# A change to a kernel

A Trainium2 kernel in raw Bass. Each change is traced through the code before it is run; then its result is given, and at the end why.

## The kernel

This version passes the check below. Parts that the changes do not touch are left out, as marked.

~~~python
from contextlib import ExitStack
import concourse.bass as bass
from concourse import mybir
F32 = mybir.dt.float32
F16 = mybir.dt.float16
BF16 = mybir.dt.bfloat16
F8 = mybir.dt.float8e4
I32 = mybir.dt.int32
U32 = mybir.dt.uint32
ALU = mybir.AluOpType
ACT = mybir.ActivationFunctionType
AX = mybir.AxisListType
P = 128
MAGIC = 12582912.0
UP = 256.0
UP2 = UP * UP
HUP = 64.0
OFF16 = 1024.0
EPS = 1e-5
def flamingo_gated_two_layers(
    nc, x, ctx, g_xattn, g_ffn, gamma, gate_w, up_w, down_w, gate_scale, up_scale, down_scale,
    Wq, bq, Wkv, bkv, Wp, bp, Wr, br, w1, b1, w2, b2, Wp1, bp1, Wp2, bp2, out,
):
    NB, S, D = x.shape
    KC = D // P
    T = NB * S
    F = gate_w.shape[1]
    FT = F // P
    HA = 8
    NJ = HA // 2
    H = 16
    HD = D // H
    NPAIR = H // 2
    E, _, I = w1.shape
    IT = I // P
    TOPK = 3
    assert S == P and T == 1024 and D == 256
    C_B1, C_GS, C_US = 0, E * IT, E * IT + FT
    C_BV = C_US + FT
    C_BP1 = C_BV + KC
    NV = C_BP1 + 1
    with ExitStack() as stack:
        def sb(name, shape, dt=F32):
            return stack.enter_context(nc.sbuf_tensor(name, shape, dt))
        def view(region, offset, shape, dt=F32):
            n = 1
            for size in shape[1:]:
                n *= size
            per = 2 if dt in (F16, BF16) else 1 if dt == F8 else 4
            flat = region[:, offset // 4:(offset + n * per) // 4]
            flat = flat if dt == F32 else flat.bitcast(dt)
            names = " ".join(f"d{i}" for i in range(len(shape) - 1))
            return flat.rearrange(f"p ({names}) -> p {names}", **{f"d{i}": v for i, v in enumerate(shape[1:])})
        def sem(name):
            return stack.enter_context(nc.semaphore(name))
        slot = [stack.enter_context(nc.psum_tensor(f"slot{i}", [P, 1024], F32)) for i in range(2)]
        tbank = [stack.enter_context(nc.psum_tensor(f"tbank{i}", [P, 512], F32)) for i in range(2)]
        obank = stack.enter_context(nc.psum_tensor("obank", [P, 512], F32))
        mbank = stack.enter_context(nc.psum_tensor("mbank", [P, 512], F32))
        scratch = sb("scratch", [P, 9600])
# ... lines 61 to 90 left out
        WQ, WK, WV, WP = (slice(i * D, (i + 1) * D) for i in range(4))
        NF = 2 * KC * F + FT * D
# ... lines 93 to 99 left out
        identf = sb("identf", [P, P])
        identh = sb("identh", [P, P], F16)
        identb = sb("identb", [P, P], BF16)
        onesf = sb("onesf", [P, P])
        pid = sb("pid", [P, 1], I32)
        bits = sb("bits", [P, 2], I32)
        odd = sb("odd", [P, 1])
        low5 = sb("low5", [P, 1])
        hmask = sb("hmask", [P, 2])
        psel = sb("psel", [P, 2])
        sel = sb("sel", [P, 2, P], BF16)
        ones_half = sb("ones_half", [P, 2, 32])
        neg_half = sb("neg_half", [P, NB])
        iota_i = sb("iota_i", [P, E], I32)
        iota_e = sb("iota_e", [P, E])
# ... lines 115 to 124 left out
        kT = view(kT_flat, 0, [P, NPAIR, T], BF16)
# ... lines 126 to 132 left out
        st6 = sb("st6", [P, 6])
        mv = sb("mv", [P, 4, 2])
        ve = sb("ve", [P, 4])
        rstd = sb("rstd", [P, 4])
        xn = [sb(f"xn{k}", [P, D]) for k in range(4)]
        csb = sb("csb", [P, D])
        qh = sb("qh", [P, 2, D], F16)
        ql = sb("ql", [P, 2, D], F16)
        kh = sb("kh", [P, D], F16)
        kl = sb("kl", [P, D], F16)
        vT = sb("vT", [P, KC, 2, P])
        msb = sb("msb", [P, 2, P])
        mT = sb("mT", [P, 2 * P], BF16)
        pA = view(stage, 0, [P, NJ, 2, KC, D])
# ... lines 147 to 157 left out
        qf = sb("qf", [P, D])
        qam = sb("qam", [P, H])
        qsc = sb("qsc", [P, H])
        qsn = sb("qsn", [P, H])
        qrs = sb("qrs", [P, H])
        qst = sb("qst", [P, H, 64], BF16)
        qT = sb("qT", [P, NPAIR, P], BF16)
        nmx = sb("nmx", [P, H])
        nb = sb("nb", [P, H])
        sm = sb("sm", [P, H])
        rsm = sb("rsm", [P, H])
        NE = 4
        ex_flat = sb("ex_flat", [P, NE * T])
        ex = view(ex_flat, 0, [P, NE, T])
        p16 = sb("p16", [P, NE, T], F16)
        pT = sb("pT", [P, 2, NB, P], BF16)
        on = sb("on", [P, D])
        oh = sb("oh", [P, KC, P], F16)
        ol = sb("ol", [P, KC, P], F16)
        wrh = sb("wrh", [P, KC, E], F16)
        wrl = sb("wrl", [P, KC, E], F16)
# ... lines 179 to 192 left out
        wq_ = sb("wq_", [P, NB, E])
        rw = sb("rw", [P, NB, 2 * E])
        cnt = sb("cnt", [P, E])
        we = sb("we", [P, E])
        coef = sb("coef", [P, NB, E])
        coef_s = sb("coef_s", [P, NB, E])
        cT = sb("cT", [E, T])
        acc = view(scratch, 0, [P, NB, D])
        w1f = [view(wattn_flat, 0, [P, KC, I]), view(kT_flat, 0, [P, KC, I])]
        w2f = [view(cs_flat, 0, [P, IT, D]), view(kT_flat, KC * I * 4, [P, IT, D])]
        WB = KC * I * 2
        w1h = [view(scratch, 16384 + i * WB, [P, KC, I], F16) for i in range(2)]
        w1l = [view(scratch, 16384 + (2 + i) * WB, [P, KC, I], F16) for i in range(2)]
        w2h = [view(scratch, 16384 + (4 + i) * WB, [P, IT, D], F16) for i in range(2)]
        w2l = [view(scratch, 16384 + (6 + i) * WB, [P, IT, D], F16) for i in range(2)]
        TW = 512
        NTH = T // TW
# ... lines 210 to 223 left out
        consts_dve = sem("consts_dve")
# ... lines 225 to 246 left out
        high_ready = {k: sem(f"high_ready_{k}") for k in ("ffn", "q", "out", "moe")}
        low_ready = {k: sem(f"low_ready_{k}") for k in ("ffn", "q", "out", "moe")}
        ctx_copied = sem("ctx_copied")
        ctx_turned = sem("ctx_turned")
        vT_ready = sem("vT_ready")
        qk_split = sem("qk_split")
        smax_filled = sem("smax_filled")
        max_ready = sem("max_ready")
        max_turned = sem("max_turned")
        mT_ready = sem("mT_ready")
        sexp_filled = sem("sexp_filled")
        pA_ready = sem("pA_ready")
        uz_filled = sem("uz_filled")
# ... lines 260 to 269 left out
        qT_ready = sem("qT_ready")
# ... lines 271 to 273 left out
        bias_ready = sem("bias_ready")
        exp_ready = sem("exp_ready")
        p_rounded = sem("p_rounded")
# ... lines 277 to 305 left out
        pool_waited = sem("pool_waited")
        act_waited = sem("act_waited")
        bias_placed = sem("bias_placed")
        Y_CREDIT = 2 * NB
        HF_BUFS = 4
        BY_DVE = (7, 15)
        NU = 2 * NJ
        FU = FT // 2
        EARLY = {4: ("smax", 1), 5: ("smax", 3), 6: ("smax", 5), 7: ("smax", 7),
                 9: ("sexp", 1), 10: ("sexp", 3), 11: ("sexp", 5), 12: ("sexp", 7)}
        LATE = {0: ("ffn", 0), 1: ("ffn", 1), 2: ("ffn", 2),
                3: ("smax", 0), 4: ("smax", 2), 5: ("smax", 4), 6: ("smax", 6),
                8: ("sexp", 0), 9: ("sexp", 2), 10: ("sexp", 4), 11: ("sexp", 6)}
        def unit(table, s, has_a, has_b):
            kind, k = table.get(s, (None, 0))
            return (kind, k) if (kind == "ffn" and has_b or kind in ("smax", "sexp") and has_a) else (None, 0)
        def moved(b, h):
            if h in BY_DVE:
                return pT_by_dve, len(BY_DVE) * b + sorted(BY_DVE).index(h) + 1
            rest = [i for i in range(H) if i not in BY_DVE]
            return pT_by_act, len(rest) * b + rest.index(h) + 1
        mb16 = mbank[:, :].bitcast(BF16).rearrange("p (c t) -> p c t", t=P)
        th16 = [t[:, :].bitcast(F16).rearrange("p (c t) -> p c t", t=P) for t in tbank]
        tb16 = [t[:, :].bitcast(BF16).rearrange("p (c t) -> p c t", t=P) for t in tbank]
        pbank, xbank = tbank
        pb16 = th16[0]
        sb16 = [t[:, :].bitcast(BF16).rearrange("p (n c t) -> p n c t", n=2, t=P) for t in slot]
        NSMALL = 18
        NCONST = 5
        block = stack.enter_context(nc.Block())
        @block.sync
        def _(sp):
# ... lines 338 to 364 left out
            for dst, src in small:
                sp.dma_start(dst, src).then_inc(in_small, 16)
            sp.dma_start(wffn[:, 0:KC * F].rearrange("p (k f) -> p k f", k=KC),
                         gate_w.rearrange("(k p) n -> p k n", p=P)).then_inc(in_ffn, 16)
# ... lines 369 to 372 left out
            def load_expert(e, par):
                sp.dma_start(w1f[par][:, :, :],
                             w1[e, :, :].rearrange("(k p) n -> p k n", p=P)).then_inc(in_w[par], 16)
                sp.dma_start(w2f[par][:, :, :],
                             w2[e, :, :].rearrange("(t p) n -> p t n", p=P)).then_inc(in_w[par], 16)
# ... lines 378 to 391 left out
        def _(pool):
            def sync(ins):
                ins.then_inc(consts_pool, 1)
                sync.n += 1
                pool.wait_ge(consts_pool, sync.n)
            sync.n = 0
            sync(nc.gpsimd.memset(identf[:, :], 0.0))
# ... lines 399 to 402 left out
            sync(nc.gpsimd.memset(neg_half[:, :], -0.5))
            assert sync.n == NCONST
            def root(n, k):
                pool.wait_ge(var_ready[k], n + 1)
                nc.gpsimd.tensor_tensor(rstd[:, k:k + 1], ve[:, k:k + 1], neg_half[:, 0:1],
                                        ALU.pow).then_inc(rstd_ready[k], 1)
            def round_probs(b, h):
                pool.wait_ge(exp_ready, H * b + h + 1)
                pool.sem_inc(pool_waited, 1)
                nc.gpsimd.tensor_scalar(p16[:, h % NE, :], ex[:, h % NE, :], 255.0, OFF16,
                                        ALU.mult, ALU.add).then_inc(p_rounded, 1)
            def body(b, first, has_a, has_b):
                for s in range(H):
                    if s == 0:
                        pool.wait_ge(qsc_ready, b + 1)
                    pool.wait_ge(negmax_ready, H * b + s + 1)
                    nc.gpsimd.tensor_tensor(nb[:, s:s + 1], nmx[:, s:s + 1], qsc[:, s:s + 1],
                                            ALU.mult).then_inc(bias_ready, 1)
                    if s >= 1:
                        round_probs(b, s - 1)
                    elif not first:
                        round_probs(b - 1, H - 1)
                    if s == 0 and has_a:
                        root(b + 2, 0)
                    if s == 4 and has_b:
                        root(b + 1, 2)
                    if s == 9 and not first:
                        root(b - 1, 3)
                    if s == 13 and has_a:
                        root(b + 2, 1)
            for n, k in ((0, 0), (0, 1), (0, 2), (1, 0), (1, 1)):
                root(n, k)
            body(0, True, True, True)
            with pool.Fori(1, NB - 2) as b:
                body(b, False, True, True)
            body(NB - 2, False, False, True)
            body(NB - 1, False, False, False)
            round_probs(NB - 1, H - 1)
            root(NB - 1, 3)
            with pool.Fori(0, E // 2) as e2:
                for par in range(2):
                    pool.wait_ge(in_w[par], 32 * e2 + 32)
                    pool.wait_ge(y_filled, NB * (2 * e2 + par) + NB)
                    pool.sem_inc(pool_waited, 1)
                    for wf, wh_, wl_ in ((w1f[par], w1h[par], w1l[par]), (w2f[par], w2h[par], w2l[par])):
                        nc.gpsimd.tensor_scalar(wh_[:, :, :], wf[:, :, :], UP, 0.0, ALU.mult, ALU.add)
# ... lines 449 to 451 left out
                    nc.gpsimd.tensor_tensor(w2l[par][:, :, :], w2f[par][:, :, :], w2h[par][:, :, :],
                                            ALU.subtract).then_inc(w_split[par], 1)
        @block.tensor
        def _(pe):
            mm = nc.tensor.matmul
            def split_mm(dst, a, al, w, wl_, extra=()):
                n = len(a)
                last = None
                for k in range(n):
                    for lhs, rhs in ((a[k], w[k]), (a[k], wl_[k]), (al[k], w[k])):
                        first = k == 0 and lhs is a[0] and rhs is w[0]
                        last = mm(dst, lhs, rhs, start=first, stop=(k == n - 1 and lhs is al[k]))
                return last
            pe.wait_ge(consts_pool, NCONST)
            pe.wait_ge(consts_dve, 1)
            pe.wait_ge(in_small, 16 * NSMALL)
            nc.tensor.transpose(mbank[:, 0:NV], rows[0:NV, :], identf[0:NV, 0:NV]).then_inc(vecs_turned, 1)
            pe.wait_ge(in_x, 32)
            for u in range(2):
# ... lines 471 to 512 left out
            pe.wait_ge(vecs_ready, 1)
            def turn(src, done):
                for k in range(KC):
                    last = nc.tensor.transpose(mbank[:, k * P:(k + 1) * P], src[:, k * P:(k + 1) * P], identf[:, :])
                last.then_inc(done, 1)
            def turn_ctx(n):
                pe.wait_ge(ctx_copied, n + 1)
                turn(csb, ctx_turned)
            def scores_max(n, u):
                j, par = u // 2, u % 2
                if u == 0:
                    pe.wait_ge(qk_split, n + 1)
                    if not isinstance(n, int) or n > 0:
                        pe.wait_ge(ffn_read, FU * n)
                else:
                    pe.wait_ge(max_ready, NU * n + u)
                r = slice(32 * j, 32 * j + 32)
                for t in range(2):
                    last = mm(xbank[:, t * 256:t * 256 + 256], qh[r, par, t * P:(t + 1) * P], kh[r, :],
                              start=True, stop=True)
                last.then_inc(smax_filled, 1)
            def turn_max(n):
                pe.wait_ge(max_ready, NU * n + NU)
                pe.wait_ge(vT_ready, n + 1)
                for t in range(2):
                    last = nc.tensor.transpose(mbank[:, t * P:(t + 1) * P], msb[:, t, :], identf[:, :])
                last.then_inc(max_turned, 1)
            def scores_exp(n, u):
                j, par = u // 2, u % 2
                if u == 0:
                    pe.wait_ge(mT_ready, n + 1)
                else:
                    pe.wait_ge(pA_ready, NU * n + u)
                r = slice(32 * j, 32 * j + 32)
                for t in range(2):
                    dst = xbank[:, t * 256:t * 256 + 256]
                    key = slice(t * P, (t + 1) * P)
                    mm(dst, kh[r, key], qh[r, par, :], start=True, stop=False)
                    mm(dst, kh[r, key], ql[r, par, :], start=False, stop=False)
                    mm(dst, kl[r, key], qh[r, par, :], start=False, stop=False)
                    last = mm(dst, sel[r, par, :], mT[r, :], start=False, stop=True)
                last.then_inc(sexp_filled, 1)
            def values_a(n):
                for what in range(2):
                    for par in range(2):
                        for t in range(2):
                            for j in range(NJ):
                                if what == 0 and par == 0 and t == 0:
                                    pe.wait_ge(pA_ready, NU * n + 2 * j + 2)
                                lhs = vT[:, t, par, 32 * j:32 * j + 32] if what == 0 else ones_half[:, par, :]
                                last = mm(mbank[32 * j:32 * j + 32, what * D:(what + 1) * D], lhs,
                                          pA[:, j, par, t, :], start=(par == 0 and t == 0),
                                          stop=(par == 1 and t == 1))
                last.then_inc(uz_filled, 1)
            def turn_x(n, k, kind):
                pe.wait_ge(xn_ready[k], n + 1)
                turn(xn[k], turned[kind])
# ... lines 570 to 582 left out
            def ffn_down(n):
                pe.wait_ge(fuse_ready, n + 1)
                for i in range(FT):
                    for part in (fh, fl):
                        last = mm(mbank[:, 0:D], part[:, i, :], wd[:, i, :],
                                  start=(i == 0 and part is fh), stop=(i == FT - 1 and part is fl))
                last.then_inc(down_filled, 1)
            def queries(n):
                pe.wait_ge(low_ready["q"], n + 1)
                split_mm(mbank[:, 0:D], [xqh[:, k, :] for k in range(KC)], [xql[:, k, :] for k in range(KC)],
                         [wah[:, k, WQ] for k in range(KC)], [wal[:, k, WQ] for k in range(KC)]).then_inc(q_filled, 1)
            def turn_q(n, half):
                if half == 0:
                    pe.wait_ge(q_stacked, n + 1)
                for c in range(half * NPAIR // 2, (half + 1) * NPAIR // 2):
                    last = nc.tensor.transpose(mb16[:, c, :],
                                               qst[:, 2 * c:2 * c + 2, :].rearrange("p a b -> p (a b)"), identb[:, :])
                last.then_inc(q_turned, 1)
            def scores(b, s, first):
                if s % (H // 2) == 0:
                    pe.wait_ge(qT_ready, 2 * b + s // (H // 2) + 1)
                if s >= 2:
                    pe.wait_ge(exp_ready, H * b + s - 1)
                elif not first:
                    pe.wait_ge(exp_ready, H * (b - 1) + H + s - 1)
                r = slice(64 * (s % 2), 64 * (s % 2) + 64)
                for t in range(2):
                    last = mm(slot[s % 2][:, t * 512:(t + 1) * 512], qT[r, s // 2, :],
                              kT[r, s // 2, t * 512:(t + 1) * 512], start=True, stop=True)
                last.then_inc(att_filled, 1)
            def turn_probs(b, h, first):
                pe.wait_ge(p_rounded, H * b + h + 1)
                if h >= 1:
                    pe.wait_ge(*moved(b, h - 1))
                elif not first:
                    pe.wait_ge(*moved(b - 1, H - 1))
                for c in range(NB):
                    last = nc.tensor.transpose(pb16[:, c, :], p16[:, h % NE, c * P:(c + 1) * P], identh[:, :])
                last.then_inc(p_turned, 1)
            def values_c(b, h, first):
                pe.wait_ge(*moved(b, h))
                if h == 0 and not first:
                    pe.wait_ge(o_normed, b)
                for c in range(NB):
                    last = mm(obank[:, h * HD:(h + 1) * HD], pT[:, h % 2, c, :],
                              vint[:, c, h * HD:(h + 1) * HD], start=(c == 0), stop=(c == NB - 1))
                last.then_inc(pv_done, 1)
            def turn_out(n):
                pe.wait_ge(o_normed, n + 1)
                turn(on, turned["out"])
            def project(n):
                pe.wait_ge(low_ready["out"], n + 1)
                split_mm(mbank[:, 0:D], [oh[:, k, :] for k in range(KC)], [ol[:, k, :] for k in range(KC)],
                         [wah[:, k, WP] for k in range(KC)], [wal[:, k, WP] for k in range(KC)]).then_inc(proj_filled, 1)
            def m_use(b, s, first, has_a, has_b):
                t, n, m = b - 1, b + 1, b + 2
                if s == 0 and has_b:
# ... lines 640 to 646 left out
                if s == 2 and has_a:
                    pe.wait_ge(qT_ready, 2 * b + 2)
                    turn_ctx(m)
                if s == 4 and has_b:
                    pe.wait_ge(qT_ready, 2 * b + 2)
                    if has_a:
                        pe.wait_ge(vT_ready, m + 1)
                    ffn_down(n)
                if s == 5 and not first:
                    if has_b:
                        pe.wait_ge(down_read, n + 1)
                    else:
                        pe.wait_ge(qT_ready, 2 * b + 2)
                    turn_out(t)
                if s == 6 and has_b:
# ... lines 662 to 685 left out
            def body(b, first, has_a, has_b):
                n, m, t = b + 1, b + 2, b - 1
                for s in range(H):
                    scores(b, s, first)
                    m_use(b, s, first, has_a, has_b)
                    extra(b, *unit(EARLY, s, has_a, has_b))
                    if s >= 3:
                        turn_probs(b, s - 3, first)
                    elif not first:
                        turn_probs(b - 1, H + s - 3, False)
                    if s >= 4:
                        values_c(b, s - 4, first)
                    elif not first:
                        values_c(b - 1, H + s - 4, False)
                    extra(b, *unit(LATE, s, has_a, has_b))
                    if s == 12 and has_a:
                        if first:
                            pe.wait_ge(qT_ready, 2 * n + 1)
                        else:
                            pe.wait_ge(low_ready["moe"], t + 1)
                        values_a(m)
            def extra(b, kind, k):
                if kind == "smax":
                    scores_max(b + 2, k)
                if kind == "sexp":
                    scores_exp(b + 2, k)
                if kind == "ffn":
                    ffn_up(b + 1, k)
            def front_a(n):
                turn_ctx(n)
                for u in range(NU):
                    scores_max(n, u)
                turn_max(n)
                for u in range(NU):
                    scores_exp(n, u)
                values_a(n)
# ... lines 722 to 736 left out
            L = NB - 1
# ... lines 738 to 806 left out
        def _(act):
# ... lines 808 to 810 left out
            act.wait_ge(in_attn, 48)
            fn(wah[:, :, :], wattn[:, :, :], ACT.Copy, scale=UP).then_inc(attn_w_hi, 1)
            for u in range(2):
                act.wait_ge(setup_filled[u], 1)
# ... lines 815 to 822 left out
            act.wait_ge(in_ffn, 48)
            fn(wffn8, wffn[:, :], ACT.Copy, saturate=False).then_inc(ffn_w8, 1)
            for n in range(NB // 2):
                u = n % 2
# ... lines 827 to 830 left out
            for c in range(KC):
                act.wait_ge(v_turned, c + 1)
                fn(vint[:, :, c * P:(c + 1) * P], tb16[c], ACT.Copy).then_inc(kv_placed, 1)
            act.sem_inc(h_relu, 4)
            def high(n, kind, dst):
                act.wait_ge(turned[kind], n + 1)
                fn(dst[:, :, :], mbank[:, 0:D].rearrange("p (k t) -> p k t", k=KC), ACT.Copy,
                   scale=UP).then_inc(high_ready[kind], 1)
            def place_values(n):
                act.wait_ge(ctx_turned, n + 1)
                src = mbank[:, 0:D].rearrange("p (t j a d) -> p t j a d", t=KC, j=NJ, a=2)
                for par in range(2):
                    dst = vT[:, :, par, :].rearrange("p t (j a d) -> p t j a d", j=NJ, a=2)
                    last = fn(dst[:, :, :, par, :], src[:, :, :, par, :], ACT.Copy)
                last.then_inc(vT_ready, 1)
            def negate_max(n):
                act.wait_ge(max_turned, n + 1)
                fn(mT[:, :], mbank[:, 0:2 * P], ACT.Copy, scale=-1.0).then_inc(mT_ready, 1)
            def exp_a(n, u):
                act.wait_ge(sexp_filled, NU * n + u + 1)
                fn(pA[:, u // 2, u % 2, :, :].rearrange("p t q -> p (t q)"), xbank[:, :],
                   ACT.Exp, scale=0.25 / UP2).then_inc(pA_ready, 1)
            def tanh_gate(n, u):
                act.wait_ge(ffn_filled, FU * n + u + 1)
                for i in range(2):
                    f = 2 * u + i
                    last = fn(th[:, f, :], xbank[:, i * P:(i + 1) * P], ACT.Tanh, scale=half_gs[:, f:f + 1])
                last.then_inc(tanh_ready, 1)
            def place_q(n, half):
                act.wait_ge(q_turned, 2 * n + half + 1)
                c = slice(half * NPAIR // 2, (half + 1) * NPAIR // 2)
                fn(qT[:, c, :], mb16[:, c, :], ACT.Copy).then_inc(qT_ready, 1)
            def high_out(n):
                act.wait_ge(turned["out"], n + 1)
                for k in range(KC):
                    last = fn(oh[:, k, :], mbank[:, k * P:(k + 1) * P], ACT.Identity, scale=vout[:, k:k + 1])
                last.then_inc(high_ready["out"], 1)
            def high_moe(n):
                act.wait_ge(turned["moe"], n + 1)
                act.sem_inc(act_waited, 1)
                fn(th_all[:, :, bass.ts(n, P)], mbank[:, 0:D].rearrange("p (k t) -> p k t", k=KC), ACT.Copy,
                   scale=UP).then_inc(high_ready["moe"], 1)
            def move_probs(b, h):
                if h in BY_DVE:
                    return
                act.wait_ge(p_turned, H * b + h + 1)
                fn(pT[:, h % 2, :, :].rearrange("p c t -> p (c t)"), pbank[:, :].bitcast(F16), ACT.Copy,
                   bias=-OFF16).then_inc(pT_by_act, 1)
            def exp_c(b, s):
                act.wait_ge(bias_ready, H * b + s + 1)
                fn(ex[:, s % NE, :], slot[s % 2][:, :], ACT.Exp, scale=qsc[:, s:s + 1],
                   bias=nb[:, s:s + 1], accum_out=sm[:, s:s + 1]).then_inc(exp_ready, 1)
            def extra(b, kind, k):
                if kind == "sexp":
                    exp_a(b + 2, k)
                if kind == "ffn":
                    tanh_gate(b + 1, k)
            def body(b, first, has_a, has_b):
                n, m, t = b + 1, b + 2, b - 1
                for s in range(H):
                    if s == 0 and has_b:
                        high(n, "ffn", xh)
                    if s == 1:
                        place_q(b, 1)
                    if s == 2 and has_a:
                        place_values(m)
                    if s == 5 and not first:
                        high_out(t)
                    if s == 6 and has_b:
                        high(n, "q", xqh)
                    if s == 8 and has_a:
                        negate_max(m)
                    if s == 10 and has_b:
                        place_q(n, 0)
                    if s == 11 and not first:
                        high_moe(t)
                    extra(b, *unit(EARLY, s, has_a, has_b))
                    if s >= 3:
                        move_probs(b, s - 3)
                    elif not first:
                        move_probs(b - 1, H + s - 3)
                    if s >= 1:
                        exp_c(b, s - 1)
                    elif not first:
                        exp_c(b - 1, H - 1)
                    extra(b, *unit(LATE, s, has_a, has_b))
            def front_a(n):
                place_values(n)
                negate_max(n)
                for u in range(NU):
                    exp_a(n, u)
# ... lines 922 to 938 left out
            act.wait_ge(diff_ready, 1)
            fn(el[:, :, :], dl[:, :, :], ACT.Exp).then_inc(exps_ready, 1)
            act.wait_ge(diff_ready, 2)
            fn(ep[:, :, :], dp[:, :, :], ACT.Exp).then_inc(exps_ready, 1)
            G1 = NTH * IT
            def expert(e, e2, par):
                act.wait_ge(bias_placed, e + 1)
                for n in range(G1):
                    i = n % IT
                    act.wait_ge(h_filled, G1 * e + n + 1)
                    act.wait_ge(h_split, G1 * e + n + 1)
                    bank = [slot[0][:, 0:512], slot[0][:, 512:1024], slot[1][:, 0:512], slot[1][:, 512:1024]][
                        (par * G1 + n) % 4]
                    fn(hf[:, (par * G1 + n) % HF_BUFS, :], bank, ACT.Relu, scale=HUP / UP2,
                       bias=b1e[par][:, i:i + 1]).then_inc(h_relu, 1)
# ... lines 954 to 956 left out
            act.wait_ge(tail_pe, 2)
            fn(hid[:, :], obank[:, 0:NB], ACT.Relu, bias=vecs[:, C_BP1:C_BP1 + 1]).then_inc(tail_act, 1)
            act.wait_ge(tail_pe, 3)
            act.wait_ge(tail_dve, 2)
            fn(sg[:, :], tbank[0][:, 0:NB], ACT.Exp, scale=-1.0, bias=bp2b[:, :]).then_inc(tail_act, 1)
        @block.vector
        def _(dve):
            ts, tt, stt = nc.vector.tensor_scalar, nc.vector.tensor_tensor, nc.vector.scalar_tensor_tensor
            dve.wait_ge(consts_pool, NCONST)
            nc.vector.memset(onesf[:, :], 1.0)
            nc.vector.memset(kst[:, :, :, :], 0.0)
            nc.vector.memset(qst[:, :, :], 0.0)
            nc.vector.memset(vT[:, :, :, :], 0.0)
            nc.vector.memset(msb[:, :, :], 0.0)
            nc.vector.memset(ones_half[:, :, :], 0.0)
            nc.vector.tensor_copy(identh[:, :], identf[:, :])
            nc.vector.tensor_copy(identb[:, :], identf[:, :])
            nc.vector.tensor_copy(iota_e[:, :], iota_i[:, :])
            ts(bits[:, 0:1], pid[:, :], 4, 1, ALU.logical_shift_right, ALU.bitwise_and)
            ts(bits[:, 1:2], pid[:, :], 31, None, ALU.bitwise_and)
            dve.drain()
            nc.vector.tensor_copy(odd[:, :], bits[:, 0:1])
            nc.vector.tensor_copy(low5[:, :], bits[:, 1:2])
            nc.vector.memset(ones_half[:, 0, 0:16], 1.0)
            nc.vector.memset(ones_half[:, 1, 16:32], 1.0)
            dve.drain()
            ts(hmask[:, 0:1], odd[:, :], -UP, UP, ALU.mult, ALU.add)
            ts(hmask[:, 1:2], odd[:, :], UP, None, ALU.mult)
            for par in range(2):
                ts(psel[:, par:par + 1], low5[:, :], float(par), None, ALU.is_equal)
            dve.drain()
            for par in range(2):
                last = ts(sel[:, par, :], onesf[:, :], psel[:, par:par + 1], None, ALU.mult)
            last.then_inc(consts_dve, 1)
            dve.wait_ge(attn_w_hi, 1)
            stt(out=wal[:, :, :], in0=wattn[:, :, :], scalar=UP, in1=wah[:, :, :],
                op0=ALU.mult, op1=ALU.subtract).then_inc(attn_w_lo, 1)
            for u in range(2):
                dve.wait_ge(ctx_hi, u + 1)
# ... lines 996 to 1017 left out
            stt(out=wrl[:, :, :], in0=wrs[:, :, :], scalar=UP, in1=wrh[:, :, :], op0=ALU.mult,
                op1=ALU.subtract).then_inc(wr_split, 1)
            for u in range(2):
                dve.wait_ge(setup_filled[u], 3)
# ... lines 1022 to 1073 left out
            def stats(n, k):
                nc.vector.bn_stats(st6[:, :], xs[:, bass.ds(n, 1), :].rearrange("p o d -> p (o d)"))
                dve.drain()
                nc.vector.bn_aggr(mv[:, k, :], st6[:, :])
                dve.drain()
                ts(ve[:, k:k + 1], mv[:, k, 1:2], EPS, None, ALU.add).then_inc(var_ready[k], 1)
            def norm(n, k):
                dve.wait_ge(rstd_ready[k], n + 1)
                ts(xn[k][:, :], xs[:, bass.ds(n, 1), :].rearrange("p o d -> p (o d)"), mv[:, k, 0:1],
                   rstd[:, k:k + 1], ALU.subtract, ALU.mult).then_inc(xn_ready[k], 1)
            def low(n, kind, dst, high, scale=None):
                dve.wait_ge(high_ready[kind], n + 1)
                for k in range(KC):
                    last = stt(out=dst[:, k, :], in0=mbank[:, k * P:(k + 1) * P],
                               scalar=UP if scale is None else scale[:, k:k + 1], in1=high[:, k, :],
                               op0=ALU.mult, op1=ALU.subtract)
                last.then_inc(low_ready[kind], 1)
            def split_qk(n):
                nc.vector.tensor_copy(csb[:, :], cs[:, n, :]).then_inc(ctx_copied, 1)
                norm(n, 0)
                dve.drain()
                ts(kh[:, :], csb[:, :], UP, None, ALU.mult)
                for par in range(2):
                    ts(qh[:, par, :], xn[0][:, :], hmask[:, par:par + 1], None, ALU.mult)
                dve.drain()
                stt(out=kl[:, :], in0=csb[:, :], scalar=UP, in1=kh[:, :], op0=ALU.mult, op1=ALU.subtract)
                for par in range(2):
                    last = stt(out=ql[:, par, :], in0=xn[0][:, :], scalar=hmask[:, par:par + 1], in1=qh[:, par, :],
                               op0=ALU.mult, op1=ALU.subtract)
                last.then_inc(qk_split, 1)
            def max_a(n, u):
                dve.wait_ge(smax_filled, NU * n + u + 1)
                c = 32 * (u // 2) + u % 2
                nc.vector.reduce_max(msb[:, :, c:c + 1].rearrange("p t a -> p (t a)"),
                                     xbank[:, :].rearrange("p (t l) -> p t l", t=2), AX.X).then_inc(max_ready, 1)
            def add_a(n):
                dve.wait_ge(uz_filled, n + 1)
                nc.vector.reciprocal(rz[:, :], mbank[:, D:2 * D])
                dve.drain()
                tt(uz[:, :], mbank[:, 0:D], rz[:, :], ALU.mult).then_inc(uz_read, 1)
                dve.wait_ge(uz_read, n + 1)
                stt(out=xs[:, n, :], in0=uz[:, :], scalar=gate_a[:, :], in1=xs[:, n, :], op0=ALU.mult, op1=ALU.add)
                dve.drain()
            def fuse(n, u):
                part = slice(2 * u, 2 * u + 2)
                dve.wait_ge(tanh_ready, FU * n + u + 1)
                stt(out=fa[:, part, :].rearrange("p f t -> p (f t)"),
                    in0=th[:, part, :].rearrange("p f t -> p (f t)"), scalar=1.0, in1=xbank[:, 0:256],
                    op0=ALU.add, op1=ALU.mult)
                dve.drain()
                for i in range(2):
                    f = 2 * u + i
                    last = stt(out=fa[:, f, :], in0=fa[:, f, :], scalar=fuse_sc[:, f:f + 1],
                               in1=xbank[:, 256 + i * P:256 + (i + 1) * P], op0=ALU.mult, op1=ALU.mult)
                last.then_inc(ffn_read, 1)
            def split_fused(n):
                dve.wait_ge(ffn_read, FU * n + FU)
                nc.vector.tensor_copy(fh[:, :, :], fa[:, :, :])
                dve.drain()
                tt(fl[:, :, :], fa[:, :, :], fh[:, :, :], ALU.subtract).then_inc(fuse_ready, 1)
            def add_ffn(n):
                dve.wait_ge(down_filled, n + 1)
                tt(yb[:, :], mbank[:, 0:D], dsb[:, :], ALU.mult).then_inc(down_read, 1)
                dve.wait_ge(down_read, n + 1)
                tt(xs[:, n, :], xs[:, n, :], yb[:, :], ALU.add)
                dve.drain()
            def quantise_q(n):
                dve.wait_ge(q_filled, n + 1)
                stt(out=qf[:, :], in0=mbank[:, 0:D], scalar=1.0 / UP2, in1=bqb[:, :], op0=ALU.mult,
                    op1=ALU.add).then_inc(q_read, 1)
                dve.wait_ge(q_read, n + 1)
                q3 = qf[:, :].rearrange("p (h d) -> p h d", d=HD)
# ... lines 1146 to 1158 left out
            def max_c(b, s):
                dve.wait_ge(att_filled, H * b + s + 1)
                nc.vector.tensor_reduce(nmx[:, s:s + 1], slot[s % 2][:, :], op=ALU.max,
                                        axis=AX.X, negate=True).then_inc(negmax_ready, 1)
            def move_probs(b, h):
                if h not in BY_DVE:
                    return
                dve.wait_ge(p_turned, H * b + h + 1)
                ts(pT[:, h % 2, :, :].rearrange("p c t -> p (c t)"), pbank[:, :].bitcast(F16),
                   -OFF16, None, ALU.add).then_inc(pT_by_dve, 1)
            def norm_out(n):
                dve.wait_ge(pv_done, H * n + H)
                tt(on[:, :].rearrange("p (h d) -> p h d", d=HD), obank[:, 0:D].rearrange("p (h d) -> p h d", d=HD),
                   rsm[:, :].unsqueeze(2).to_broadcast([P, H, HD]), ALU.mult).then_inc(o_normed, 1)
            def add_out(n):
                dve.wait_ge(proj_filled, n + 1)
                stt(out=yb[:, :], in0=mbank[:, 0:D], scalar=gate_c[:, :], in1=bpb[:, :], op0=ALU.mult,
                    op1=ALU.add).then_inc(proj_read, 1)
                dve.wait_ge(proj_read, n + 1)
                tt(xs[:, n, :], xs[:, n, :], yb[:, :], ALU.add)
                dve.drain()
            def low_moe(n):
                dve.wait_ge(high_ready["moe"], n + 1)
                tok = bass.ts(n, P)
                stt(out=tl_all[:, :, tok], in0=mbank[:, 0:D].rearrange("p (k t) -> p k t", k=KC), scalar=UP,
                    in1=th_all[:, :, tok], op0=ALU.mult, op1=ALU.subtract).then_inc(low_ready["moe"], 1)
            def take_scales(b):
                if not isinstance(b, int) or b > 0:
                    dve.wait_ge(exp_ready, H * b)
                    nc.vector.reciprocal(rsm[:, :], sm[:, :])
                    dve.drain()
                nc.vector.tensor_copy(qsc[:, :], qsn[:, :]).then_inc(qsc_ready, 1)
            def extra(b, kind, k):
                if kind == "smax":
                    max_a(b + 2, k)
            def body(b, first, has_a, has_b):
                n, m, t = b + 1, b + 2, b - 1
                for s in range(H):
                    if s == 4 and not first:
                        norm_out(t)
                    max_c(b, s)
                    if s == 0:
                        take_scales(b)
                    extra(b, *unit(EARLY, s, has_a, has_b))
                    if s >= 3:
                        move_probs(b, s - 3)
                    elif not first:
                        move_probs(b - 1, H + s - 3)
                    if 1 <= s <= FU and has_b:
                        fuse(n, s - 1)
                    if s == FU and has_b:
                        split_fused(n)
                    if s == 0 and has_b:
                        low(n, "ffn", xl, xh)
                    if s == 0 and has_a:
                        stats(m, 0)
                    if s == 1 and has_a:
                        split_qk(m)
                    if s == 4 and has_b:
                        add_ffn(n)
                        stats(n, 2)
                    if s == 5 and has_b:
                        norm(n, 2)
                    if s == 5 and not first:
                        low(t, "out", ol, oh, vout)
                    if s == 6 and has_b:
                        low(n, "q", xql, xqh)
                    if s == 7 and has_b:
                        quantise_q(n)
                    if s == 9 and not first:
                        add_out(t)
                        stats(t, 3)
                    if s == 10 and not first:
                        norm(t, 3)
                    if s == 11 and not first:
                        low_moe(t)
                    if s == 13 and has_a:
                        add_a(m)
                        stats(m, 1)
                    if s == 14 and has_a:
                        norm(m, 1)
                    extra(b, *unit(LATE, s, has_a, has_b))
            def front_a(n):
                stats(n, 0)
                split_qk(n)
                for u in range(NU):
                    max_a(n, u)
                add_a(n)
                stats(n, 1)
                norm(n, 1)
# ... lines 1249 to 1378 left out
_INS = ["x", "ctx_2048", "g_xattn", "g_ffn", "L0_xattn_gamma", "L0_ffn_gate_w", "L0_ffn_up_w", "L0_ffn_down_w",
# ... lines 1380 to 1382 left out
_OUTS = [((8, 128, 256), "float32")]
def kernel(**inputs):
# ... lines 1385 to 1390 left out
    for name in _INS:
# ... lines 1392 to 1395 left out
        args.append(nc.dram_tensor(f"in_{name}_dram", a.shape, _mybir.dt.from_np(a.dtype), kind="ExternalInput").ap())
    for i, (shape, dtype) in enumerate(_OUTS):
        dt = _mybir.dt.from_np(_np.dtype(dtype))
        args.append(nc.dram_tensor(f"out_{i}_dram", shape, dt, kind="ExternalOutput").ap())
# ... lines 1400 to 1403 left out
~~~

## The check

Each version is built for the chip and then run in the instruction-level simulator with its race detector on. The run must end, and the outputs must be finite and agree with the reference within bounds. A version can fail by a data race, a semaphore race, a deadlock, NaN or inf, wrong values, a read of memory that it has not written, or a refusal by the build. The simulator fills memory that was never written with NaN and refuses most reads of bytes that still belong to an earlier tile.

## Change 1, to the kernel above

~~~diff
--- before.py
+++ after.py
@@ -103,9 +103,9 @@
         onesf = sb("onesf", [P, P])
         pid = sb("pid", [P, 1], I32)
         bits = sb("bits", [P, 2], I32)
-        odd = sb("odd", [P, 1])
         low5 = sb("low5", [P, 1])
-        hmask = sb("hmask", [P, 2])
+        hmask = sb("hmask", [P, HA])
+        head = sb("head", [P, 1])
         psel = sb("psel", [P, 2])
         sel = sb("sel", [P, 2, P], BF16)
         ones_half = sb("ones_half", [P, 2, 32])
@@ -136,8 +136,10 @@
         rstd = sb("rstd", [P, 4])
         xn = [sb(f"xn{k}", [P, D]) for k in range(4)]
         csb = sb("csb", [P, D])
-        qh = sb("qh", [P, 2, D], F16)
-        ql = sb("ql", [P, 2, D], F16)
+        qh = sb("qh", [P, D], F16)
+        ql = sb("ql", [P, D], F16)
+        qmh = sb("qmh", [P, HA, D], F16)
+        qml = sb("qml", [P, HA, D], F16)
         kh = sb("kh", [P, D], F16)
         kl = sb("kl", [P, D], F16)
         vT = sb("vT", [P, KC, 2, P])
@@ -161,12 +163,12 @@
         qsn = sb("qsn", [P, H])
         qrs = sb("qrs", [P, H])
         qst = sb("qst", [P, H, 64], BF16)
-        qT = sb("qT", [P, NPAIR, P], BF16)
+        qT = sb("qT", [P, NPAIR, 2, P], BF16)
         nmx = sb("nmx", [P, H])
         nb = sb("nb", [P, H])
         sm = sb("sm", [P, H])
         rsm = sb("rsm", [P, H])
-        NE = 4
+        NE = 3
         ex_flat = sb("ex_flat", [P, NE * T])
         ex = view(ex_flat, 0, [P, NE, T])
         p16 = sb("p16", [P, NE, T], F16)
@@ -196,7 +198,7 @@
         we = sb("we", [P, E])
         coef = sb("coef", [P, NB, E])
         coef_s = sb("coef_s", [P, NB, E])
-        cT = sb("cT", [E, T])
+        cT = view(scratch, 8192, [P, T])[0:E, :]
         acc = view(scratch, 0, [P, NB, D])
         w1f = [view(wattn_flat, 0, [P, KC, I]), view(kT_flat, 0, [P, KC, I])]
         w2f = [view(cs_flat, 0, [P, IT, D]), view(kT_flat, KC * I * 4, [P, IT, D])]
@@ -250,6 +252,8 @@
         ctx_turned = sem("ctx_turned")
         vT_ready = sem("vT_ready")
         qk_split = sem("qk_split")
+        q_high_masked = sem("q_high_masked")
+        q_low_masked = sem("q_low_masked")
         smax_filled = sem("smax_filled")
         max_ready = sem("max_ready")
         max_turned = sem("max_turned")
@@ -406,6 +410,12 @@
                 pool.wait_ge(var_ready[k], n + 1)
                 nc.gpsimd.tensor_tensor(rstd[:, k:k + 1], ve[:, k:k + 1], neg_half[:, 0:1],
                                         ALU.pow).then_inc(rstd_ready[k], 1)
+            def mask_q(n, u, dst, src, done):
+                if u == 0:
+                    pool.wait_ge(qk_split, n + 1)
+                    pool.sem_inc(pool_waited, 1)
+                nc.gpsimd.tensor_scalar(dst[:, u, :], src[:, :], hmask[:, u:u + 1], 0.0, ALU.mult,
+                                        ALU.add).then_inc(done, 1)
             def round_probs(b, h):
                 pool.wait_ge(exp_ready, H * b + h + 1)
                 pool.sem_inc(pool_waited, 1)
@@ -424,14 +434,28 @@
                         round_probs(b - 1, H - 1)
                     if s == 0 and has_a:
                         root(b + 2, 0)
+                    if s in (2, 3) and has_a:
+                        for u in range((s - 2) * HA // 2, (s - 1) * HA // 2):
+                            mask_q(b + 2, u, qmh, qh, q_high_masked)
+                    if s in (5, 6, 7, 8) and has_a:
+                        for u in range((s - 5) * 2, (s - 4) * 2):
+                            mask_q(b + 2, u, qml, ql, q_low_masked)
                     if s == 4 and has_b:
                         root(b + 1, 2)
                     if s == 9 and not first:
                         root(b - 1, 3)
                     if s == 13 and has_a:
                         root(b + 2, 1)
-            for n, k in ((0, 0), (0, 1), (0, 2), (1, 0), (1, 1)):
-                root(n, k)
+            pool.wait_ge(consts_dve, 1)
+            for n in range(2):
+                root(n, 0)
+                for u in range(HA):
+                    mask_q(n, u, qmh, qh, q_high_masked)
+                for u in range(HA):
+                    mask_q(n, u, qml, ql, q_low_masked)
+                root(n, 1)
+                if n == 0:
+                    root(n, 2)
             body(0, True, True, True)
             with pool.Fori(1, NB - 2) as b:
                 body(b, False, True, True)
@@ -519,16 +543,14 @@
                 pe.wait_ge(ctx_copied, n + 1)
                 turn(csb, ctx_turned)
             def scores_max(n, u):
-                j, par = u // 2, u % 2
+                pe.wait_ge(q_high_masked, HA * n + u + 1)
                 if u == 0:
-                    pe.wait_ge(qk_split, n + 1)
                     if not isinstance(n, int) or n > 0:
                         pe.wait_ge(ffn_read, FU * n)
                 else:
                     pe.wait_ge(max_ready, NU * n + u)
-                r = slice(32 * j, 32 * j + 32)
                 for t in range(2):
-                    last = mm(xbank[:, t * 256:t * 256 + 256], qh[r, par, t * P:(t + 1) * P], kh[r, :],
+                    last = mm(xbank[:, t * 256:t * 256 + 256], qmh[:, u, t * P:(t + 1) * P], kh[:, :],
                               start=True, stop=True)
                 last.then_inc(smax_filled, 1)
             def turn_max(n):
@@ -539,6 +561,7 @@
                 last.then_inc(max_turned, 1)
             def scores_exp(n, u):
                 j, par = u // 2, u % 2
+                pe.wait_ge(q_low_masked, HA * n + u + 1)
                 if u == 0:
                     pe.wait_ge(mT_ready, n + 1)
                 else:
@@ -547,9 +570,9 @@
                 for t in range(2):
                     dst = xbank[:, t * 256:t * 256 + 256]
                     key = slice(t * P, (t + 1) * P)
-                    mm(dst, kh[r, key], qh[r, par, :], start=True, stop=False)
-                    mm(dst, kh[r, key], ql[r, par, :], start=False, stop=False)
-                    mm(dst, kl[r, key], qh[r, par, :], start=False, stop=False)
+                    mm(dst, kh[:, key], qmh[:, u, :], start=True, stop=False)
+                    mm(dst, kh[:, key], qml[:, u, :], start=False, stop=False)
+                    mm(dst, kl[:, key], qmh[:, u, :], start=False, stop=False)
                     last = mm(dst, sel[r, par, :], mT[r, :], start=False, stop=True)
                 last.then_inc(sexp_filled, 1)
             def values_a(n):
@@ -605,10 +628,9 @@
                     pe.wait_ge(exp_ready, H * b + s - 1)
                 elif not first:
                     pe.wait_ge(exp_ready, H * (b - 1) + H + s - 1)
-                r = slice(64 * (s % 2), 64 * (s % 2) + 64)
                 for t in range(2):
-                    last = mm(slot[s % 2][:, t * 512:(t + 1) * 512], qT[r, s // 2, :],
-                              kT[r, s // 2, t * 512:(t + 1) * 512], start=True, stop=True)
+                    last = mm(slot[s % 2][:, t * 512:(t + 1) * 512], qT[:, s // 2, s % 2, :],
+                              kT[:, s // 2, t * 512:(t + 1) * 512], start=True, stop=True)
                 last.then_inc(att_filled, 1)
             def turn_probs(b, h, first):
                 pe.wait_ge(p_rounded, H * b + h + 1)
@@ -859,7 +881,10 @@
             def place_q(n, half):
                 act.wait_ge(q_turned, 2 * n + half + 1)
                 c = slice(half * NPAIR // 2, (half + 1) * NPAIR // 2)
-                fn(qT[:, c, :], mb16[:, c, :], ACT.Copy).then_inc(qT_ready, 1)
+                for par in range(2):
+                    r = slice(64 * par, 64 * par + 64)
+                    last = fn(qT[r, c, par, :], mb16[r, c, :], ACT.Copy)
+                last.then_inc(qT_ready, 1)
             def high_out(n):
                 act.wait_ge(turned["out"], n + 1)
                 for k in range(KC):
@@ -905,14 +930,14 @@
                     if s == 11 and not first:
                         high_moe(t)
                     extra(b, *unit(EARLY, s, has_a, has_b))
+                    if s >= 1:
+                        exp_c(b, s - 1)
+                    elif not first:
+                        exp_c(b - 1, H - 1)
                     if s >= 3:
                         move_probs(b, s - 3)
                     elif not first:
                         move_probs(b - 1, H + s - 3)
-                    if s >= 1:
-                        exp_c(b, s - 1)
-                    elif not first:
-                        exp_c(b - 1, H - 1)
                     extra(b, *unit(LATE, s, has_a, has_b))
             def front_a(n):
                 place_values(n)
@@ -966,22 +991,22 @@
             nc.vector.memset(onesf[:, :], 1.0)
             nc.vector.memset(kst[:, :, :, :], 0.0)
             nc.vector.memset(qst[:, :, :], 0.0)
+            nc.vector.memset(qT[:, :, :, :], 0.0)
             nc.vector.memset(vT[:, :, :, :], 0.0)
             nc.vector.memset(msb[:, :, :], 0.0)
             nc.vector.memset(ones_half[:, :, :], 0.0)
             nc.vector.tensor_copy(identh[:, :], identf[:, :])
             nc.vector.tensor_copy(identb[:, :], identf[:, :])
             nc.vector.tensor_copy(iota_e[:, :], iota_i[:, :])
-            ts(bits[:, 0:1], pid[:, :], 4, 1, ALU.logical_shift_right, ALU.bitwise_and)
+            ts(bits[:, 0:1], pid[:, :], 4, None, ALU.logical_shift_right)
             ts(bits[:, 1:2], pid[:, :], 31, None, ALU.bitwise_and)
             dve.drain()
-            nc.vector.tensor_copy(odd[:, :], bits[:, 0:1])
+            nc.vector.tensor_copy(head[:, :], bits[:, 0:1])
             nc.vector.tensor_copy(low5[:, :], bits[:, 1:2])
             nc.vector.memset(ones_half[:, 0, 0:16], 1.0)
             nc.vector.memset(ones_half[:, 1, 16:32], 1.0)
             dve.drain()
-            ts(hmask[:, 0:1], odd[:, :], -UP, UP, ALU.mult, ALU.add)
-            ts(hmask[:, 1:2], odd[:, :], UP, None, ALU.mult)
+            ts(hmask[:, :], iota_e[:, 0:HA], head[:, :], None, ALU.is_equal)
             for par in range(2):
                 ts(psel[:, par:par + 1], low5[:, :], float(par), None, ALU.is_equal)
             dve.drain()
@@ -1093,13 +1118,10 @@
                 norm(n, 0)
                 dve.drain()
                 ts(kh[:, :], csb[:, :], UP, None, ALU.mult)
-                for par in range(2):
-                    ts(qh[:, par, :], xn[0][:, :], hmask[:, par:par + 1], None, ALU.mult)
+                ts(qh[:, :], xn[0][:, :], UP, None, ALU.mult)
                 dve.drain()
                 stt(out=kl[:, :], in0=csb[:, :], scalar=UP, in1=kh[:, :], op0=ALU.mult, op1=ALU.subtract)
-                for par in range(2):
-                    last = stt(out=ql[:, par, :], in0=xn[0][:, :], scalar=hmask[:, par:par + 1], in1=qh[:, par, :],
-                               op0=ALU.mult, op1=ALU.subtract)
+                last = stt(out=ql[:, :], in0=xn[0][:, :], scalar=UP, in1=qh[:, :], op0=ALU.mult, op1=ALU.subtract)
                 last.then_inc(qk_split, 1)
             def max_a(n, u):
                 dve.wait_ge(smax_filled, NU * n + u + 1)
~~~

### Trace

1. Hunks in order:
 - `odd` removed, `hmask` widened to [P, HA], `head` added.
 - `qh`, `ql` become [P, D]; `qmh`, `qml` [P, HA, D] F16 are new.
 - `qT` becomes [P, NPAIR, 2, P]. `NE` goes from 4 to 3, which resizes the `ex` and `p16` rings.
 - `cT` moves into `scratch` at byte 8192.
 - Semaphores `q_high_masked`, `q_low_masked` are added.
 - Pool gains `mask_q`, placed at s = 2, 3 (high) and 5 to 8 (low), and in the prologue after a `consts_dve` wait.
 - `scores_max`, `scores_exp` use full 128-row operands; `scores` uses `qT[:, s // 2, s % 2, :]`.
 - `place_q` writes two half-partition blocks.
 - ACT's body issues `exp_c` before `move_probs`.
 - DVE setup zeroes `qT` and builds `hmask` from `iota_e` and `head`; `split_qk` writes unmasked halves.

2. Space per partition: `qmh`+`qml` add 8192 bytes, `qh`+`ql` drop 1024, `qT` adds 2048, `ex` drops 4096, `p16` drops 2048, `cT` drops 4096, `hmask` adds 24, and `head` replaces `odd`. The net is 1000 bytes less. No space refusal follows.

3. Masks. Partition p gets `head` = p >> 4, in 0..7, and `hmask[p, u]` is 1 where u equals it. Unit u = 2j + par covers rows 32j + 16par = 16u onward, the old selection. UP now comes from `ts(qh[:, :], xn[0][:, :], UP, ...)`, so the scale stays UP. `iota_e` and `bits` are written before the first drain, `head` before the second, and `hmask` is read on Pool only after `pool.wait_ge(consts_dve, 1)`. The slice `iota_e[:, 0:HA]` needs E >= 8; E is not printed.

4. Does a later `split_qk` overwrite `qh` or `ql` under Pool's reads? For item n, `scores_exp(n, 7)` waits `q_low_masked` at 8n + 8. Then `exp_a`, `pA_ready`, `values_a` and `uz_filled` lead to `add_a(n)` on DVE, which precedes the next `split_qk`. The same chain precedes `qk_split` for n + 1, so Pool rewrites `qmh` and `qml` only after PE's last read. Both reuse edges are closed.

5. Mask counts for b = 0, m = 2: Pool's s = 2 makes u 0..3 and s = 3 makes 4..7, so `q_high_masked` reaches 24. PE's first use is LATE step 3, needing 17. Pool's step 5 gives low units 0 and 1, while PE wants unit 0 at LATE step 8 and unit 7 at EARLY step 12, after Pool step 8. Pool's step 3 needs only `negmax_ready` for head 3, and that comes from `max_c` ahead of DVE's `extra`. No cycle appears. In the prologue the root order (0,0), (0,1), (0,2), (1,0), (1,1) is kept.

6. `qT`: the DVE memset precedes `consts_dve`, PE waits for that before its first transpose, and `place_q` waits `q_turned`. Even heads read rows 0..63 live and zeros in 64..127; odd heads the reverse. The unused halves are initialised, so no NaN enters. The SBUF and PSUM start partitions 0 and 64 match in each copy.

7. `cT` occupies scratch bytes 8192..12287. `acc` ends at 8192 and `w1h` starts at 16384, so no printed MoE view overlaps. Other scratch users and the `cT` writer are left out, so this place is left open.

8. Ring of three, ordinary head: `exp_c(b, h)` writes slot h % 3, last used by head h - 3. Its bias `nb` is issued at Pool step h, after `round_probs(b, h - 3)` at step h - 2. The Trainium skill gives in-order start per Q7 core, and these operands stay on the same partitions; completion through the bias output therefore follows the earlier read of `ex`. For `p16`, ACT has passed `move_probs(h - 3)` when that head is not in `BY_DVE`. The usual reuse has an ordering path.

9. Does the ring survive the wrap between batches? H = 16 and 16 % 3 = 1. Head 15 uses slot 15 % 3 = 0, and head 0 of the next batch also uses slot 0. With NE = 4 the slots were 3 and 0. The index is `h % NE` or `s % NE`, with no term in b, so heads 15 and 0 are adjacent users of one slot.

10. Follow `ex[:, 0]` from b = 0 to b = 1. ACT step 0 issues `exp_c(0, 15)`, raising `exp_ready` to 16. ACT step 1 issues `exp_c(1, 0)`, which waits `bias_ready` >= 17. Pool's step 0 of b = 1 issues `nb` for head 0, giving `bias_ready` 17, and only then `round_probs(0, 15)`, which reads `ex[:, 0]`. So 17 says nothing about that read. Between the two exps ACT also has `move_probs(0, 13)`, an ffn gate and `place_q(1, 1)`. In the printed PE body `turn_probs(0, 15)`, the first PE step needing the rounding of head 15, comes only at step 2. Nothing orders ACT's write of head 0 after Pool's read of head 15.

11. Could that `turn_probs` protect ACT in some other way? PE step 2 of b = 1 begins with `scores(1, 2)`, waiting `exp_ready` >= H * 1 + 2 - 1 = 17. That is completion of `exp_c(1, 0)` itself. So PE cannot reach `turn_probs(0, 15)` before the write, and no edge can come from there.

12. The same wrap in `p16[:, 0]`: `round_probs(1, 0)` at Pool step 1 waits `exp_ready` >= 17 and writes slot 0. `turn_probs(0, 15)` reads slot 0 after `exp_ready` >= 17 and `p_rounded` >= 16. Both wait for that same `exp_ready` event. Pool has no wait on `p_turned`, and its step 1 needs, besides that `exp_ready`, head 1's maximum, from scores issued before PE step 2. This pair is unordered too, and head 15 may be transposed with head 0's probabilities.

13. `BY_DVE` head 7 is another thin place. For head 10, slot 1 holds head 7's data, and ACT skips `move_probs(b, 7)`. With `has_a`, LATE step 10's `exp_a` follows PE's `turn_probs(b, 7)`; in the last two batches that route is absent. It is secondary, since step 10 is met first.

14. Ranking: the wrap conflict on `ex` and `p16` arises at the first batch boundary, before the MoE phase and any output comparison. It is missing order on every schedule; overlap timing only decides whether values suffer as well. The waits are cumulative and Pool's increments stay ordered, so the fault is in the data rather than the semaphore counts. The forecast is a data race on slot 0 between head 15 of one batch and head 0 of the next.

Verdict before the run: it fails with a data race (chance of passing: 4 in 100).

### Result

The version failed with a data race.

~~~text
RaceCondition: Single-core race (core 0)
WRITE(ex_flat) without proper synchronization with prior op READ(ex_flat) which is Pool instruction #99, but this WRITE is only synchronized with Pool instructions through #98.
Prior Instruction I-318 :  PL TensorScalarPtr out=[dt.float16@p16_set:[[3072, 128], [1, 1024]]] in=[dt.float32@ex_flat_set:[[3072, 128], [1, 1024]], 255, 1024] op0=AluOpType.mult reverse0=False op1=AluOpType.add reverse1=False apply_transpose=False is_tensor_scalar_addr=False is_scalar_tensor_tensor=False is_tensor_tensor_scan=False negate_second_output=False  update:S[p_rounded]++1
Current Instruction I-4277 : ACT Activation wait:S[bias_ready]>=R[Activation_tmp_4274] out=[dt.float32@ex_flat_set:[[3072, 128], [1, 1024]], dt.float32@sm_set:[[16, 128], [1, 1]]] in=[dt.float32@slot0_set:[[1024, 128], [1, 1024]], dt.float32@nb_set:[[16, 128], [1, 1]], dt.float32@qsc_set:[[16, 128], [1, 1]], 0] func=ActivationFunctionType.Exp  update:S[exp_ready]++1
~~~

## Trying a fix

Step 10 found this: I-318, Pool #99, is `round_probs(0, 15)`; #98 is head 0's `nb`, all that I-4277's `bias_ready` wait covers. Step 12 gives the same slip in `p16`. Head 0 needs waits on `p_rounded` and `p_turned`, which keep `NE = 3` and its space.

~~~diff
--- before.py
+++ after.py
@@ -419,4 +419,6 @@
             def round_probs(b, h):
                 pool.wait_ge(exp_ready, H * b + h + 1)
+                if h == 0 and (not isinstance(b, int) or b > 0):
+                    pool.wait_ge(p_turned, H * b)
                 pool.sem_inc(pool_waited, 1)
                 nc.gpsimd.tensor_scalar(p16[:, h % NE, :], ex[:, h % NE, :], 255.0, OFF16,
@@ -903,4 +905,6 @@
                    bias=-OFF16).then_inc(pT_by_act, 1)
             def exp_c(b, s):
+                if s == 0 and (not isinstance(b, int) or b > 0):
+                    act.wait_ge(p_rounded, H * b)
                 act.wait_ge(bias_ready, H * b + s + 1)
                 fn(ex[:, s % NE, :], slot[s % 2][:, :], ACT.Exp, scale=qsc[:, s:s + 1],
~~~

At head 0 both counts are 16b, so head 15 has been rounded and transposed before slot 0 is rewritten. Pool waits at step 1 for PE step 2, which needs only the exp of head 0 and the ACT move of head 14, so no cycle shows in printed lines. Head 10 is covered because `nb` of head 11 follows `scores` of head 11. No space is added. The place of `cT` in `scratch` remains the main risk. Chance of passing: 77 in 100.

The patched version passed the check.

The pass confirms the two head-0 waits together. It proves neither hunk alone, nor the patch on a chip, where it was not run. The patch cures the fault and keeps `NE = 3`, but head 0's rounding, and Pool's later `nb` products behind it, no longer overlap head 15's transposes.

The forecast's "needs only" is false: `turn_probs` also waits on `p_rounded`, and with `has_a` `turn_ctx` waits on `ctx_copied`.

## Why change 1 failed

The rule that decides the case comes from the message and the code: a wait on a count that a compute instruction raises covers that instruction and the compute work its engine issued before it, and nothing that engine issued after. Before the change `NE = 4` divided the 16 heads. Head 15 used slot 3, and slot 0's previous user, head 12, was rounded before head 0's `nb`. A chip is exposed too: the Trainium skill's architecture page calls unsynchronised concurrent access a real hazard (not run).

The trace in hindsight. The trace's forecast of a data race was right. Steps 9, 10 and 11 decided it, and step 12's `p16` pair is sound in the code, though the message does not name it; no run tested it alone.

Step 5 is false in "needs only `negmax_ready` for head 3": Pool step 3 of batch 0 also waits `exp_ready` >= 3 in `round_probs(0, 2)`. No cycle follows.

Step 13 is false in "another thin place": `round_probs(b, 10)` at Pool step 11 follows the wait for head 11's maximum, and DVE issues that `max_c` after `move_probs(b, 7)`, which waits `p_turned`. This holds in the last batches too, and the patched version passed with no wait added there.

Steps 3 and 7 left E and the other scratch users open. The patched version keeps both lines and passed the check, though the left-out lines remain unseen.

To carry over. When a ring indexed by head alone changes depth, test whether the depth divides the head count, and check at the batch wrap that some wait on the writer's engine, at the write or earlier, covers the last read of that slot.
